# A change to a kernel

A Trainium2 kernel in raw Bass. Each change is traced through the code before it is run; then its result is given, and at the end why.

## The inputs

From the reference program:

~~~python
kernel_name = 'mk_dlrm_tower_d1_rec_r8_325c94'
~~~

The reference program's inputs, by name, type and shape:

~~~text
dense_ctx: float32 [2048, 16]
ids: int32 [2048, 40]
tbl_0: float32 [12500, 64]
tbl_1: float32 [1250, 64]
tbl_2: float32 [1250, 64]
tbl_3: float32 [125000, 64]
tbl_4: float32 [1250, 64]
tbl_5: float32 [12500, 64]
tbl_6: float32 [125000, 64]
tbl_7: float32 [1000, 64]
tbl_8: float32 [1000, 64]
tbl_9: float32 [125000, 64]
tbl_10: float32 [12500, 64]
tbl_11: float32 [1250, 64]
tbl_12: float32 [12500, 64]
tbl_13: float32 [1250, 64]
tbl_14: float32 [1000, 64]
tbl_15: float32 [1250, 64]
tbl_16: float32 [1250, 64]
tbl_17: float32 [1250, 64]
tbl_18: float32 [1250, 64]
tbl_19: float32 [1250, 64]
tbl_20: float32 [1000, 64]
tbl_21: float32 [1000, 64]
tbl_22: float32 [1250, 64]
tbl_23: float32 [1000, 64]
tbl_24: float32 [1250, 64]
tbl_25: float32 [12500, 64]
tbl_26: float32 [12500, 64]
tbl_27: float32 [1250, 64]
tbl_28: float32 [1250, 64]
tbl_29: float32 [12500, 64]
tbl_30: float32 [1250, 64]
tbl_31: float32 [1000, 64]
tbl_32: float32 [1000, 64]
tbl_33: float32 [1000, 64]
tbl_34: float32 [1000, 64]
tbl_35: float32 [1250, 64]
tbl_36: float32 [1250, 64]
tbl_37: float32 [1000, 64]
tbl_38: float32 [1000, 64]
tbl_39: float32 [1250, 64]
W_top1: float32 [796, 512]
b_top1: float32 [512]
W_top2: float32 [512, 256]
b_top2: float32 [256]
W_top3: float32 [256, 1]
L0_rec_W: float32 [780, 64, 64]
~~~

## The kernel

This version passes the check below.

~~~python
import concourse.bass as bass
import concourse.mybir as mybir
import numpy as np
from contextlib import ExitStack
B, F, D, DENSE = 2048, 40, 64, 16
N1, N2 = 512, 256
P128 = 128
GROUPS = 2
GB = B // GROUPS
HALF = 512
CHUNKS = GB // HALF
TILES = GB // P128
PAIRS = F // 2
def block_list():
    out = []
    for k in reversed(range(PAIRS)):
        for i in (2 * k + 1, 2 * k):
            out += [(i, jp) for jp in range(PAIRS - 1, k, -1)]
        out.append((2 * k, k))
    return out
BLOCKS = block_list()
NB = len(BLOCKS)
QUADS = NB // 4
ZQ = 16
ZT = -(-QUADS // ZQ)
DENSE_ROW = 16
W_COLS = 2 * D
LOAD_BLOCKS = 8
FIELDS = F - 1
START = {}
for _n, (_i, _jp) in enumerate(BLOCKS):
    START.setdefault(_i, _n)
COUNT = {i: sum(1 for a, _ in BLOCKS if a == i) for i in START}
def z_place(n, half):
    q, strip = n // 4, n % 4
    return 32 * strip + 2 * (q % ZQ) + half, q // ZQ
U_SLOTS, P_SLOTS, WF_SLOTS, WQ_SLOTS = 3, 8, 2, 3
MLP_STEPS = N1 // P128 + N2 // P128 + 1
def tr_at(r):
    return (r - 1) ** 2 if r >= 2 else -6 + 2 * r
def pe_order():
    steps = []
    for g in range(GROUPS):
        for r in range(PAIRS):
            at = tr_at(r)
            steps.append((g * NB + at - 0.5, ("tr", g, r)))
        for n in range(NB):
            steps.append((g * NB + n, ("main", g, n)))
        for q in range(QUADS):
            at = g * NB + 4 * q + 5.2
            steps.append((min(at, g * NB + NB - 0.6), ("red", g, q)))
        for m in range(MLP_STEPS):
            steps.append((g * NB + NB - 0.55 + 0.001 * m, ("mlp", g, m)))
    return [s for _, s in sorted(steps, key=lambda x: x[0])]
PE_STEPS = pe_order()
U_USES = [s for s in PE_STEPS if s[0] != "red"]
U_AT = {s: k for k, s in enumerate(U_USES)}
def field_seq(g, f):
    return g * FIELDS + (FIELDS - 1 - f)
def hi_key(g, f):
    if f >= FIELDS - 2 and (g or f == FIELDS - 1):
        return g * NB - 0.57 + 0.001 * (FIELDS - 1 - f)
    return g * NB + START[f + 1] + min(0.5 * COUNT[f + 1], 3.0) + 0.1
def act_order():
    steps = []
    for g in range(GROUPS):
        for r in range(PAIRS):
            at = tr_at(r)
            steps.append((g * NB + at - 0.4, ("v", g, r)))
        for f in range(FIELDS):
            steps.append((hi_key(g, f), ("hi", g, f)))
        for q in range(QUADS):
            first = g == 0 and q < WQ_SLOTS
            steps.append((-20 + q if first else g * NB + 4 * q - 8, ("wh", g, q)))
        for t in range(ZT):
            q = min(ZQ * (t + 1), QUADS) - 1
            steps.append((min(g * NB + 4 * q + 5.5, g * NB + NB - 0.58), ("z", g, t)))
        for m in range(MLP_STEPS):
            steps.append((g * NB + NB - 0.55 + 0.001 * m, ("mlp", g, m)))
    return [s for _, s in sorted(steps, key=lambda x: x[0])]
def dve_order():
    steps = []
    for g in range(GROUPS):
        for n in range(NB):
            steps.append((g * NB + n, ("mul", g, n)))
        for f in range(FIELDS):
            steps.append((max(hi_key(g, f) + 0.05, g * NB - 0.01) - 0.00001 * f, ("lo", g, f)))
    return [s for _, s in sorted(steps, key=lambda x: x[0])]
def sp_order():
    steps = []
    for g in range(GROUPS):
        for r in range(PAIRS):
            before = tr_at(r - 1) if r else -8
            steps.append((g * NB + max(before + 0.3, tr_at(r) - 8), ("nat", g, r)))
        for f in range(FIELDS):
            if f >= FIELDS - 2:
                at = g * NB + tr_at(PAIRS - 1 - f // 2) + 0.7 - 0.001 * f
            else:
                at = max(hi_key(g, f + 2) + 0.07, g * NB + 0.001, g * NB + tr_at(PAIRS - 1 - f // 2) - 0.3)
            steps.append((at - 0.00001 * f, ("dup", g, f)))
        for c in range(NB // LOAD_BLOCKS):
            at = g * NB + LOAD_BLOCKS * c - 19
            steps.append((min(at, -18) if g == 0 and c < 2 else at, ("w", g, c)))
    return [s for _, s in sorted(steps, key=lambda x: x[0])]
AHEAD, PACE = 2.5, 3.9
def pool_order():
    total = GROUPS * PAIRS * TILES * 2
    steps, done = [("wl", w) for w in range(WQ_SLOTS)], 0
    for w in range(WQ_SLOTS, GROUPS * QUADS):
        g, q = divmod(w, QUADS)
        pairs = min((4 * q + 3) ** 0.5 + AHEAD, PAIRS)
        need = min(total, max(int((g * PAIRS + pairs) * TILES * 2) + 4, int(PACE * w)))
        steps += [("gather", x) for x in range(done, need)]
        done = max(done, need)
        steps.append(("wl", w))
    return steps
STAGE_TILES = 4
UNIT = STAGE_TILES * 2
def build(nc, ids, tables, dense_t, w_blocks, w1, b1, w2, b2, w3, y):
    fp32, fp32r, i32 = mybir.dt.float32, mybir.dt.float32r, mybir.dt.int32
    ALU = mybir.AluOpType
    ACT = mybir.ActivationFunctionType
    emb = nc.dram_tensor("emb_scratch", [GROUPS, PAIRS, GB, P128], fp32, kind="Internal").ap()
    ctx = ExitStack()
    with ctx:
        def sb(name, shape, dt=fp32):
            return ctx.enter_context(nc.sbuf_tensor(name, shape, dt))
        def sem(name):
            return ctx.enter_context(nc.semaphore(name))
        V = sb("V", [P128, PAIRS, GB])
        dup = sb("dup", [P128, 2, GB])
        hl = sb("hl", [P128, 2, GB], fp32r)
        wf = sb("wf", [P128, WF_SLOTS, LOAD_BLOCKS * W_COLS])
        wh = sb("wh", [P128, WQ_SLOTS, 4 * W_COLS], fp32r)
        wl = sb("wl", [P128, WQ_SLOTS, 4 * W_COLS], fp32r)
        P = sb("P", [P128, P_SLOTS, GB])
        z = sb("z", [P128, ZT, GB])
        w1s = sb("w1s", [P128, ZT, N1])
        w2s = sb("w2s", [P128, N1 // P128, N2])
        w3s = sb("w3s", [P128, N2 // P128])
        b1s = sb("b1s", [P128, N1 // P128])
        b2s = sb("b2s", [P128, N2 // P128])
        stage = sb("stage", [P128, 2, STAGE_TILES, P128])
        nat = sb("nat", [P128, TILES, P128])
        idx = sb("idx", [P128, GROUPS * TILES, F], i32)
        ident = sb("ident", [P128, P128])
        sel = sb("sel", [P128, 62])
        Ups = ctx.enter_context(nc.psum_tensor("Ups", [P128, U_SLOTS, GB], fp32))
        Zps = ctx.enter_context(nc.psum_tensor("Zps", [P128, GB], fp32))
        consts_loaded = sem("consts_loaded")
        idx_loaded = sem("idx_loaded")
        ident_zeroed = sem("ident_zeroed")
        ident_ready = sem("ident_ready")
        sel_zeroed = sem("sel_zeroed")
        sel_ready = sem("sel_ready")
        gathered = [sem("gathered0"), sem("gathered1")]
        emb_written = [sem("emb_written0"), sem("emb_written1")]
        nat_loaded = sem("nat_loaded")
        dup_loaded = [sem("dup_loaded0"), sem("dup_loaded1")]
        wf_loaded = [sem("wf_loaded0"), sem("wf_loaded1")]
        dense_loaded = sem("dense_loaded")
        tr_done = sem("tr_done")
        main_done = sem("main_done")
        red_done = sem("red_done")
        mlp_done = sem("mlp_done")
        mul_done = sem("mul_done")
        lo_done = sem("lo_done")
        v_done = sem("v_done")
        hi_done = sem("hi_done")
        wh_done = sem("wh_done")
        z_done = sem("z_done")
        mlp_out = sem("mlp_out")
        wl_done = sem("wl_done")
        y_written = sem("y_written")
        block = ctx.enter_context(nc.Block())
        def wait(eng, s, value):
            if value > 0:
                eng.wait_ge(s, value)
        @block.sync
        def _(sp):
            sp.dma_start(idx[:, :, :], ids.rearrange("(t p) f -> p t f", p=P128)).then_inc(idx_loaded, 16)
            for dst, src in (
                (w1s[:, :, :], w1), (w2s[:, :, :], w2.rearrange("(k p) n -> p k n", p=P128)),
                (w3s[:, :], w3),
                (b1s[:, :], b1),
                (b2s[:, :], b2),
            ):
                sp.dma_start(dst, src).then_inc(consts_loaded, 16)
            for kind, g, x in sp_order():
                if kind == "w":
                    c = g * (NB // LOAD_BLOCKS) + x
                    wait(sp, wl_done, 2 * (c - 1))
                    wait(sp, wh_done, 2 * (c - 1))
                    for h in range(2):
                        sp.dma_start(wf[D * h:D * h + D, c % WF_SLOTS, :],
                                     w_blocks[:, x * LOAD_BLOCKS * W_COLS:(x + 1) * LOAD_BLOCKS * W_COLS]
                                     ).then_inc(wf_loaded[c % WF_SLOTS], 16)
                elif kind == "nat":
                    m = g * PAIRS + x
                    wait(sp, tr_done, m)
                    wait(sp, emb_written[0], 16 * (m + 1))
                    wait(sp, emb_written[1], 16 * (m + 1))
                    sp.dma_start(nat[:, :, :], emb[g, x].rearrange("(t p) c -> p t c", p=P128)
                                 ).then_inc(nat_loaded, 16)
                else:
                    s = field_seq(g, x)
                    wait(sp, lo_done, s - 1)
                    wait(sp, v_done, g * PAIRS + PAIRS - x // 2)
                    for h in range(2):
                        sp.dma_start(dup[D * h:D * h + D, s % 2, :],
                                     V[D * (x % 2):D * (x % 2) + D, x // 2, :]).then_inc(dup_loaded[s % 2], 16)
            sp.wait_ge(y_written, 16 * GROUPS)
        @block.gpsimd
        def _(pool):
            pool.memset(ident[:, :], 0.0).then_inc(ident_zeroed, 1)
            pool.wait_ge(ident_zeroed, 1)
            pool.affine_select(out=ident[:, :], in_=ident[:, :], compare_op=ALU.not_equal, fill=1.0, base=0,
                               pattern=[[-1, P128]], channel_multiplier=1).then_inc(ident_ready, 1)
            pool.wait_ge(idx_loaded, 16)
            n_units = GROUPS * PAIRS * 2
            def write_out(u):
                g, rest = divmod(u, PAIRS * 2)
                r, h = divmod(rest, 2)
                pool.wait_ge(gathered[u % 2], 16 * UNIT * (u // 2 + 1))
                rows = slice(h * STAGE_TILES * P128, (h + 1) * STAGE_TILES * P128)
                pool.dma_start(emb[g, r, rows, :].rearrange("(t p) c -> p t c", p=P128), stage[:, u % 2, :, :]
                               ).then_inc(emb_written[u % 2], 16)
            for kind, x in pool_order():
                if kind == "gather":
                    u, k = divmod(x, UNIT)
                    g, rest = divmod(u, PAIRS * 2)
                    r, h = divmod(rest, 2)
                    t, f = k // 2, k % 2
                    if k == 0 and u >= 2:
                        pool.wait_ge(emb_written[u % 2], 16 * (u // 2))
                    field = 2 * (PAIRS - 1 - r) + f
                    tile = g * TILES + h * STAGE_TILES + t
                    pool.indirect_dma_start(
                        out=stage[:, u % 2, t, D * f:D * f + D], out_offset=None, in_=tables[field][:, :],
                        in_offset=bass.IndirectOffsetOnAxis(ap=idx[:, tile, field:field + 1], axis=0),
                    ).then_inc(gathered[u % 2], 16)
                    if k == 3 and u >= 1:
                        write_out(u - 1)
                    if u == n_units - 1 and k == UNIT - 1:
                        write_out(u)
                else:
                    c = x // 2
                    pool.wait_ge(wf_loaded[c % WF_SLOTS], 32 * (c // WF_SLOTS + 1))
                    pool.wait_ge(wh_done, x + 1)
                    wait(pool, main_done, 4 * (x - WQ_SLOTS + 1))
                    half = slice((x % 2) * 4 * W_COLS, (x % 2 + 1) * 4 * W_COLS)
                    pool.tensor_tensor(wl[:, x % WQ_SLOTS, :], wf[:, c % WF_SLOTS, half], wh[:, x % WQ_SLOTS, :],
                                       ALU.subtract).then_inc(wl_done, 1)
        @block.scalar
        def _(act):
            act.wait_ge(consts_loaded, 16 * 5)
            for kind, g, x in act_order():
                if kind == "v":
                    slot = U_AT[("tr", g, x)] % U_SLOTS
                    act.wait_ge(tr_done, g * PAIRS + x + 1)
                    if g:
                        act.wait_ge(mul_done, (g - 1) * NB + NB - PAIRS + x + 1)
                    act.copy(V[:, PAIRS - 1 - x, :], Ups[:, slot, :]).then_inc(v_done, 1)
                elif kind == "hi":
                    s = field_seq(g, x)
                    act.wait_ge(dup_loaded[s % 2], 32 * (s // 2 + 1))
                    if s >= 2:
                        g2, f2 = divmod(s - 2, FIELDS)
                        f2 = FIELDS - 1 - f2
                        act.wait_ge(main_done, g2 * NB + START[f2] + COUNT[f2])
                    act.copy(hl[:, s % 2, :], dup[:, s % 2, :]).then_inc(hi_done, 1)
                elif kind == "wh":
                    w = g * QUADS + x
                    c = w // 2
                    act.wait_ge(wf_loaded[c % WF_SLOTS], 32 * (c // WF_SLOTS + 1))
                    wait(act, main_done, 4 * (w - WQ_SLOTS + 1))
                    wait(act, wl_done, w - WQ_SLOTS + 1)
                    half = slice((w % 2) * 4 * W_COLS, (w % 2 + 1) * 4 * W_COLS)
                    act.copy(wh[:, w % WQ_SLOTS, :], wf[:, c % WF_SLOTS, half]).then_inc(wh_done, 1)
                elif kind == "z":
                    act.wait_ge(red_done, g * QUADS + min(ZQ * (x + 1), QUADS))
                    act.copy(z[:, x, :], Zps[:, :]).then_inc(z_done, 1)
                    if x == ZT - 1:
                        act.wait_ge(z_done, (g + 1) * ZT)
                        act.dma_start(z[DENSE_ROW:DENSE_ROW + DENSE, x, :],
                                      dense_t[:, g * GB:(g + 1) * GB]).then_inc(dense_loaded, 16)
                else:
                    slot = U_AT[("mlp", g, x)] % U_SLOTS
                    act.wait_ge(mlp_done, g * MLP_STEPS + x + 1)
                    if x < 4:
                        act.activation(P[:, x, :], Ups[:, slot, :], ACT.Relu, bias=b1s[:, x:x + 1]
                                       ).then_inc(mlp_out, 1)
                    elif x < 6:
                        act.activation(P[:, x, :], Ups[:, slot, :], ACT.Relu, bias=b2s[:, x - 4:x - 3]
                                       ).then_inc(mlp_out, 1)
                    else:
                        act.copy(P[0:1, 6, :], Ups[0:1, slot, :]).then_inc(mlp_out, 1)
                        act.wait_ge(mlp_out, (g + 1) * MLP_STEPS)
                        act.dma_start(y[g * GB:(g + 1) * GB, :].rearrange("n o -> o n"), P[0:1, 6, :]
                                      ).then_inc(y_written, 16)
        @block.vector
        def _(dve):
            dve.memset(sel[:, :], 0.0).then_inc(sel_zeroed, 1)
            dve.wait_ge(sel_zeroed, 1)
            dve.memset(sel[0:D, 30:31], 1.0).then_inc(sel_ready, 1)
            dve.memset(sel[D:P128, 31:32], 1.0).then_inc(sel_ready, 1)
            for kind, g, x in dve_order():
                if kind == "mul":
                    n = g * NB + x
                    slot = U_AT[("main", g, x)] % U_SLOTS
                    dve.wait_ge(main_done, n + 1)
                    dve.wait_ge(v_done, g * PAIRS + PAIRS - BLOCKS[x][1])
                    wait(dve, red_done, (n - P_SLOTS) // 4 + 1)
                    if g and x < P_SLOTS:
                        dve.wait_ge(y_written, 16 * g)
                        dve.wait_ge(mlp_done, MLP_STEPS * g)
                    dve.tensor_tensor(P[:, n % P_SLOTS, :], Ups[:, slot, :], V[:, BLOCKS[x][1], :], ALU.mult
                                      ).then_inc(mul_done, 1)
                else:
                    s = field_seq(g, x)
                    dve.wait_ge(hi_done, s + 1)
                    dve.tensor_tensor(hl[D:P128, s % 2, :], dup[D:P128, s % 2, :], hl[D:P128, s % 2, :], ALU.subtract
                                      ).then_inc(lo_done, 1)
        @block.tensor
        def _(pe):
            pe.wait_ge(ident_ready, 1)
            pe.wait_ge(sel_ready, 2)
            pe.wait_ge(consts_loaded, 16 * 5)
            def wait_slot(step):
                k = U_AT[step] - U_SLOTS
                if k < 0:
                    return
                kind, g, x = U_USES[k]
                if kind == "main":
                    pe.wait_ge(mul_done, g * NB + x + 1)
                elif kind == "tr":
                    pe.wait_ge(v_done, g * PAIRS + x + 1)
                else:
                    pe.wait_ge(mlp_out, g * MLP_STEPS + x + 1)
            for step in PE_STEPS:
                kind, g, x = step
                if kind != "red":
                    wait_slot(step)
                    slot = U_AT[step] % U_SLOTS
                if kind == "tr":
                    m = g * PAIRS + x
                    pe.wait_ge(nat_loaded, 16 * (m + 1))
                    for t in range(TILES):
                        last = pe.transpose(Ups[:, slot, P128 * t:P128 * (t + 1)], nat[:, t, :], ident[:, :])
                    last.then_inc(tr_done, 1)
                elif kind == "main":
                    i = BLOCKS[x][0]
                    w, s = g * QUADS + x // 4, field_seq(g, i)
                    pe.wait_ge(wh_done, w + 1)
                    pe.wait_ge(wl_done, w + 1)
                    pe.wait_ge(lo_done, s + 1)
                    cols = slice((x % 4) * W_COLS, (x % 4 + 1) * W_COLS)
                    for c in range(CHUNKS):
                        out = Ups[:, slot, HALF * c:HALF * (c + 1)]
                        v = hl[:, s % 2, HALF * c:HALF * (c + 1)]
                        pe.matmul(out, wh[:, w % WQ_SLOTS, cols], v, start=True, stop=False)
                        last = pe.matmul(out, wl[:, w % WQ_SLOTS, cols], v, start=False, stop=True)
                    last.then_inc(main_done, 1)
                elif kind == "red":
                    q = x % ZQ
                    pe.wait_ge(mul_done, g * NB + 4 * x + 4)
                    if q == 0:
                        wait(pe, z_done, g * ZT + x // ZQ)
                    for c in range(CHUNKS):
                        for strip in range(4):
                            n = g * NB + 4 * x + strip
                            last = pe.matmul(Zps[32 * strip:32 * strip + 32, HALF * c:HALF * (c + 1)],
                                             sel[:, 30 - 2 * q:62 - 2 * q],
                                             P[:, n % P_SLOTS, HALF * c:HALF * (c + 1)],
                                             start=q == 0, stop=q == ZQ - 1 or x == QUADS - 1)
                    last.then_inc(red_done, 1)
                elif x < 4:
                    for c in range(CHUNKS):
                        for k in range(ZT):
                            if x == 0 and c == 0 and k >= ZT - 2:
                                pe.wait_ge(z_done, g * ZT + k + 1)
                            if x == 0 and c == 0 and k == ZT - 1:
                                pe.wait_ge(dense_loaded, 16 * (g + 1))
                            last = pe.matmul(Ups[:, slot, HALF * c:HALF * (c + 1)],
                                             w1s[:, k, P128 * x:P128 * (x + 1)], z[:, k, HALF * c:HALF * (c + 1)],
                                             start=k == 0, stop=k == ZT - 1)
                    last.then_inc(mlp_done, 1)
                elif x < 6:
                    m = x - 4
                    for c in range(CHUNKS):
                        for k in range(4):
                            if x == 4 and c == 0:
                                pe.wait_ge(mlp_out, g * MLP_STEPS + k + 1)
                            last = pe.matmul(Ups[:, slot, HALF * c:HALF * (c + 1)],
                                             w2s[:, k, P128 * m:P128 * (m + 1)], P[:, k, HALF * c:HALF * (c + 1)],
                                             start=k == 0, stop=k == 3)
                    last.then_inc(mlp_done, 1)
                else:
                    for c in range(CHUNKS):
                        for k in range(2):
                            if c == 0:
                                pe.wait_ge(mlp_out, g * MLP_STEPS + 5 + k)
                            last = pe.matmul(Ups[0:1, slot, HALF * c:HALF * (c + 1)], w3s[:, k:k + 1],
                                             P[:, 4 + k, HALF * c:HALF * (c + 1)], start=k == 0, stop=k == 1)
                    last.then_inc(mlp_done, 1)
def kernel(**inputs):
    import concourse.bacc as bacc
    from concourse.bass_utils import run_bass_kernel_spmd
    W = np.asarray(inputs["L0_rec_W"])
    first = {}
    for i in range(F):
        first[i] = sum(F - 1 - a for a in range(i))
    wb = np.zeros((D, NB, 2, D), W.dtype)
    for n, (i, jp) in enumerate(BLOCKS):
        for half in range(2):
            j = 2 * jp + half
            if j > i:
                wb[:, n, half, :] = W[first[i] + j - i - 1]
    W1 = np.asarray(inputs["W_top1"])
    w1 = np.zeros((P128, ZT, N1), W1.dtype)
    for n, (i, jp) in enumerate(BLOCKS):
        for half in range(2):
            j = 2 * jp + half
            if j > i:
                row, tile = z_place(n, half)
                w1[row, tile] = W1[first[i] + j - i - 1]
    pairs = F * (F - 1) // 2
    w1[DENSE_ROW:DENSE_ROW + DENSE, ZT - 1] = W1[pairs:]
    arrays = {
        "ids": np.ascontiguousarray(inputs["ids"]),
        "dense_t": np.ascontiguousarray(np.asarray(inputs["dense_ctx"]).T),
        "w_blocks": wb.reshape(D, NB * W_COLS),
        "w1": w1,
        "b1": np.ascontiguousarray(np.asarray(inputs["b_top1"]).reshape(-1, P128).T),
        "w2": np.ascontiguousarray(inputs["W_top2"]),
        "b2": np.ascontiguousarray(np.asarray(inputs["b_top2"]).reshape(-1, P128).T),
        "w3": np.ascontiguousarray(np.asarray(inputs["W_top3"]).reshape(-1, P128).T),
    }
    for f in range(F):
        arrays[f"tbl_{f}"] = np.ascontiguousarray(inputs[f"tbl_{f}"])
    nc = bacc.Bacc("TRN2", target_bir_lowering=False, num_devices=1)
    t = {k: nc.dram_tensor(k, a.shape, mybir.dt.from_np(a.dtype), kind="ExternalInput").ap()
         for k, a in arrays.items()}
    y = nc.dram_tensor("y", [B, 1], mybir.dt.float32, kind="ExternalOutput").ap()
    build(nc, t["ids"], [t[f"tbl_{f}"] for f in range(F)], t["dense_t"], t["w_blocks"], t["w1"], t["b1"],
          t["w2"], t["b2"], t["w3"], y)
    r = run_bass_kernel_spmd(nc, [arrays], core_ids=[0])
    return r.results[0]["y"]
~~~

## The check

Each version is built for the chip and then run in the instruction-level simulator with its race detector on. The run must end, and the outputs must be finite and agree with the reference within bounds. A version can fail by a data race, a semaphore race, a deadlock, NaN or inf, wrong values, a read of memory that it has not written, or a refusal by the build. The simulator fills memory that was never written with NaN and refuses most reads of bytes that still belong to an earlier tile.

## Change 1, to the kernel above

~~~diff
--- before.py
+++ after.py
@@ -37,7 +37,7 @@
 U_SLOTS, P_SLOTS, WF_SLOTS, WQ_SLOTS = 3, 8, 2, 3
 MLP_STEPS = N1 // P128 + N2 // P128 + 1
 def tr_at(r):
-    return (r - 1) ** 2 if r >= 2 else -6 + 2 * r
+    return max((r - 1) ** 2, r * r - 7) if r >= 2 else -6 + 2 * r
 def pe_order():
     steps = []
     for g in range(GROUPS):
@@ -102,13 +102,14 @@
             at = g * NB + LOAD_BLOCKS * c - 19
             steps.append((min(at, -18) if g == 0 and c < 2 else at, ("w", g, c)))
     return [s for _, s in sorted(steps, key=lambda x: x[0])]
-AHEAD, PACE = 2.5, 3.9
+AHEAD, PACE = 1.5, 3.9
 def pool_order():
     total = GROUPS * PAIRS * TILES * 2
-    steps, done = [("wl", w) for w in range(WQ_SLOTS)], 0
+    done = UNIT
+    steps = [("gather", x) for x in range(UNIT)] + [("wl", w) for w in range(WQ_SLOTS)]
     for w in range(WQ_SLOTS, GROUPS * QUADS):
         g, q = divmod(w, QUADS)
-        pairs = min((4 * q + 3) ** 0.5 + AHEAD, PAIRS)
+        pairs = min((4 * q + 9) ** 0.5 + AHEAD, PAIRS)
         need = min(total, max(int((g * PAIRS + pairs) * TILES * 2) + 4, int(PACE * w)))
         steps += [("gather", x) for x in range(done, need)]
         done = max(done, need)
@@ -179,14 +180,15 @@
         @block.sync
         def _(sp):
             sp.dma_start(idx[:, :, :], ids.rearrange("(t p) f -> p t f", p=P128)).then_inc(idx_loaded, 16)
-            for dst, src in (
-                (w1s[:, :, :], w1), (w2s[:, :, :], w2.rearrange("(k p) n -> p k n", p=P128)),
-                (w3s[:, :], w3),
-                (b1s[:, :], b1),
-                (b2s[:, :], b2),
-            ):
-                sp.dma_start(dst, src).then_inc(consts_loaded, 16)
             for kind, g, x in sp_order():
+                if (kind, g, x) == ("w", 0, 5):
+                    for dst, src in (
+                        (w1s[:, :, :], w1), (w2s[:, :, :], w2.rearrange("(k p) n -> p k n", p=P128)),
+                        (w3s[:, :], w3),
+                        (b1s[:, :], b1),
+                        (b2s[:, :], b2),
+                    ):
+                        sp.dma_start(dst, src).then_inc(consts_loaded, 16)
                 if kind == "w":
                     c = g * (NB // LOAD_BLOCKS) + x
                     wait(sp, wl_done, 2 * (c - 1))
@@ -253,7 +255,6 @@
                                        ALU.subtract).then_inc(wl_done, 1)
         @block.scalar
         def _(act):
-            act.wait_ge(consts_loaded, 16 * 5)
             for kind, g, x in act_order():
                 if kind == "v":
                     slot = U_AT[("tr", g, x)] % U_SLOTS
@@ -286,6 +287,8 @@
                                       dense_t[:, g * GB:(g + 1) * GB]).then_inc(dense_loaded, 16)
                 else:
                     slot = U_AT[("mlp", g, x)] % U_SLOTS
+                    if g == 0 and x == 0:
+                        act.wait_ge(consts_loaded, 16 * 5)
                     act.wait_ge(mlp_done, g * MLP_STEPS + x + 1)
                     if x < 4:
                         act.activation(P[:, x, :], Ups[:, slot, :], ACT.Relu, bias=b1s[:, x:x + 1]
@@ -325,7 +328,6 @@
         def _(pe):
             pe.wait_ge(ident_ready, 1)
             pe.wait_ge(sel_ready, 2)
-            pe.wait_ge(consts_loaded, 16 * 5)
             def wait_slot(step):
                 k = U_AT[step] - U_SLOTS
                 if k < 0:
@@ -375,6 +377,8 @@
                                              start=q == 0, stop=q == ZQ - 1 or x == QUADS - 1)
                     last.then_inc(red_done, 1)
                 elif x < 4:
+                    if g == 0 and x == 0:
+                        pe.wait_ge(consts_loaded, 16 * 5)
                     for c in range(CHUNKS):
                         for k in range(ZT):
                             if x == 0 and c == 0 and k >= ZT - 2:
~~~

### Trace

1. Hunks in order.
   - `tr_at` gains `r * r - 7`. This moves the keys of "tr" (PE), "v" (ACT), "nat" and "dup" (SP), and through `U_AT` the slots of Ups.
   - `AHEAD` drops to 1.5, eight gathers go ahead of the first "wl" steps, and the pace formula uses `4 * q + 9`. This touches stage, `gathered`, `emb_written` and the Pool order.
   - The five constant loads on SP move to just before ("w", 0, 5). This touches w1s, w2s, w3s, b1s, b2s and `consts_loaded`.
   - ACT loses its opening wait on `consts_loaded` and gains one at mlp g=0, x=0. PE does the same.

2. Sizes. PAIRS is 20, and pair step r stands for k = 19 - r. It contributes r blocks for field 2k+1, then r blocks plus one for field 2k. So `START[2k+1]` = r², `START[2k]` = r² + r, NB = 400, QUADS = 100, ZT = 7, MLP_STEPS = 7 and FIELDS = 39.

3. The new `tr_at`. r=2 gives max(1, -3) = 1, r=3 gives 4 and r=4 gives max(9, 9) = 9, all as before. r=5 gives max(16, 18) = 18, r=10 gives 93 instead of 81, r=11 gives 114 instead of 100, and r=19 gives 354 instead of 324. From r=5 on, each transpose sits 7.5 block keys before its pair's first block. Which consumers are keyed by something other than `tr_at`?

4. `hi_key` is one: `START[f + 1] + min(0.5 * COUNT[f + 1], 3.0) + 0.1`. For f = 2k+1, the first field of pair step r, field f+1 is the second field of step r-1. Its start is (r-1)² + (r-1) = r² - r and its count is r. From r=6 on the key is therefore r² - r + 3.1. The "v" key of the same pair is `tr_at(r) - 0.4`, or r² - 7.4. The question is whether "v" still precedes "hi" on ACT.

5. Early trip, r=5, f=29: "v" is at 17.6 and "hi" at 20 + 2.5 + 0.1 = 22.6, so "v" comes first. At r=10, f=19: "v" is at 92.6 and "hi" at 90 + 3.1 = 93.1, so "v" is first by half a key.

6. Trip r=11, k=8, f=17. START[18] = 110 and COUNT[18] = 11, so "hi" is at 113.1. "v" of r=11 is at 114 - 0.4 = 113.6. The order has flipped: ACT issues ("hi", 0, 17) before ("v", 0, 11).

7. What does that "hi" wait for? `s = field_seq(0, 17)` = 21, and `act.wait_ge(dup_loaded[s % 2], 32 * (s // 2 + 1))` asks dup_loaded[1] for 352. Odd s values 1, 3, ..., 21 make eleven loads of 32 each, which is exactly 352. The load with s=21 must therefore have landed; without it the semaphore can stand no higher than 320, since later dups follow it on SP.

8. Load s=21 is SP's ("dup", 0, 17). Before its DMAs it runs `wait(sp, v_done, g * PAIRS + PAIRS - x // 2)`, which is 20 - 8 = 12. `v_done` is incremented only by the "v" copies on ACT, one each. They are issued in r order, so the value 12 needs r = 11. That copy stands behind the blocked "hi" on ACT. Could another engine supply the twelfth increment? No other `.then_inc(v_done, 1)` is printed.

9. The cycle is thus ACT at hi(0,17), waiting on dup s=21; SP at dup(0,17), waiting on v_done >= 12; and v(0,11) behind hi(0,17) on ACT. PE may finish tr(0,11), keyed at 113.5, but this changes neither wait. No timing breaks the cycle. With the earlier `tr_at(11)` = 100 the "v" key was 99.6, ahead of 113.1. The same inversion holds for every later r, such as r=19 with "hi" at 345.1 and "v" at 353.6.

10. Does anything fail sooner? On Pool, the first eight gathers fill unit 0 of stage, and `k == 3 and u >= 1` issues no write-out among them. With `done = UNIT` the next gather index is 8, so none is repeated or skipped. At w=3, pairs = 21^0.5 + 1.5 = 6.08 and need = int(97.3) + 4 = 101. At w=28, near the stall, pairs = 121^0.5 + 1.5 = 12.5 and need = 204. Units through pair step 11 end at gather 192, and the last of them is written out at index 195 by `if k == 3 and u >= 1`. wl(28) itself waits for main_done 104, so gathers for r=11 are issued before work near block 113 depends on them.

11. Constants. SP reaches ("w", 0, 5) at key 40 - 19 = 21, before the stall, and its loads need no semaphore. w1s, w2s, w3s and the biases are read only in mlp steps. PE's first reader is mlp x=0, behind `pe.wait_ge(consts_loaded, 16 * 5)`, and ACT's first bias read is behind its own wait for 80. Five loads make 80 in total, so only the full total passes. ident and sel come from Pool and DVE and keep their waits. The moved waits close cleanly.

12. Slots of Ups. `U_AT` is rebuilt from the same PE_STEPS, and `wait_slot` waits on the previous user of the slot by kind. A changed interleaving of "tr" and "main" therefore keeps its guards: `mul_done` for main and `v_done` for tr. nat is reloaded only after `wait(sp, tr_done, m)`. The delayed "v" copies still precede mul use of their pair: the first mul reading step r's V is block (r+1)² - 1, and it also waits on `v_done`. No race appears before key 113.

13. Weighing. The Pool pacing, moved constants and slot changes hold as far as group 0 runs. The certain fault is the inverted ACT order at r=11, which closes a circular wait between ACT and SP in group 0, ahead of any output. The forecast is a deadlock on every schedule.

Verdict before the run: it deadlocks (chance of passing: 2 in 100).

### Result

The version deadlocked.

~~~text
DeadlockException: Deadlock detected!
simulate(): machine quiescent with 6 timeline(s) still parked — deadlock:
  Core 0: ACT waits for SP, SP waits for ACT.
  Core 0: ACT is stuck at I-4093 (EventSemaphore, just before kernel.py:272): dup_loaded1 (Sem112) is 320 and must be >= 352. SP I-253 (DMACopy, kernel.py:212) would add 16, but SP is stuck at it; 57 more instructions would add to it.
  Core 0: SP is stuck at I-253 (DMACopy, kernel.py:212): v_done (Sem122) is 11 and must be >= 12. ACT I-4096 (TensorCopy, kernel.py:264) would add 1, but comes 2 instructions after I-4093, where ACT is stuck; 28 more instructions would add to it.
  Core 0: PE is stuck at I-9754 (EventSemaphore, just before kernel.py:363): v_done (Sem122) is 11 and must be >= 12. ACT I-4096 (TensorCopy, kernel.py:264) would add 1, but comes 2 instructions after I-4093, where ACT is stuck; 28 more instructions would add to it.
  Core 0: DVE is stuck at I-5577 (TensorTensor, kernel.py:325): hi_done (Sem123) is 21 and must be >= 22. ACT I-4094 (TensorCopy, kernel.py:272) would add 1, but comes 1 instruction after I-4093, where ACT is stuck; 56 more instructions would add to it.
  Core 0: PL is stuck at I-1768 (EventSemaphore, just before kernel.py:254): wh_done (Sem124) is 31 and must be >= 32. ACT I-4100 (TensorCopy, kernel.py:280) would add 1, but comes 4 instructions after I-4093, where ACT is stuck; 168 more instructions would add to it.
~~~

## Trying a fix

Step 9 of the trace already found this: ACT's `dup_loaded1` at 320 of 352 and SP's `v_done` at 11 of 12 are its two waits. A repair must put "v" before "hi" for every r from 11 on; `tr_at` moves all dependent orders together.

~~~diff
--- before.py
+++ after.py
@@ -38,5 +38,5 @@
 MLP_STEPS = N1 // P128 + N2 // P128 + 1
 def tr_at(r):
-    return max((r - 1) ** 2, r * r - 7) if r >= 2 else -6 + 2 * r
+    return max((r - 1) ** 2, min(r * r - 7, r * r - r + 3)) if r >= 2 else -6 + 2 * r
 def pe_order():
     steps = []
~~~

For r >= 11, "v" now has key r² - r + 2.6, "dup" 2.7 and "hi" 3.1 above r² - r, so ACT feeds SP first; r up to 10 keeps its keys. Transposes remain later than in the original. The risk is Pool: `AHEAD` is smaller, but pairs = sqrt(4q + 9) + 1.5 still covers r + 1 pairs before any transpose that wl can wait for. Later group 1 steps have not yet run, which leaves some doubt. Chance of passing: 88 in 100.

The patched version passed the check.

The run confirms that the order "v", "dup", "hi" ends the deadlock, and both groups finish in the simulator; the patched version was not run on a chip. The patch is a cure. It gives up part of the delay: `tr_at(19)` is 345 instead of 354. The forecast's "Transposes remain later than in the original" holds only from r = 5; below that the keys are equal. The moved constants and Pool pacing were not tested alone.

## Why change 1 failed

The rule comes from the code and the message: a wait cannot be met by an increment that comes later in the same engine's program, even through another engine. Before the change `(r - 1) ** 2` kept "v" ahead of that "hi" by r + 2.5 keys from r = 6 on. A chip would hang too: the Trainium skill's page "Debugging Trainium Hangs" names unsatisfiable semaphore waits as a cause.

The trace in hindsight. Steps 6 to 9 decided it, and they hold. The message prints no sort keys, but it shows the "hi" copy ahead of the "v" copy on ACT. PE's park on `v_done` is the `wait_slot` of block 116, three uses of Ups after tr(0,11), as step 9 allowed. The failing run stops there in group 0, so it did not reach the readers behind the `consts_loaded` waits of step 11. The patched version keeps those waits and the Pool pacing of step 10, and its pass supports both in the simulator.

To carry over. When a change delays one family of steps in key-sorted engine programs, compare its new keys at early, middle and last trips with every step on the same engine that depends on it through another engine. Here the order of r² - 7.4 and r² - r + 3.1 flips only at r = 11, so early trips alone look safe.
